# Double-buffering the scatter index tile and relaxing its reuse wait in the attention block's routing stage

A Trainium2 kernel in raw Bass, reviewed for correctness before it was run.

## The reference

~~~python
import numpy as np
import jax
import jax.numpy as jnp
def _softmax(x, axis=-1):
    return jax.nn.softmax(x, axis=axis)
def _gelu(x):
    return jax.nn.gelu(x, approximate=True)
def _silu(x):
    return jax.nn.silu(x)
def _sigmoid(x):
    return jax.nn.sigmoid(x)
def _layernorm(x, axis=-1, eps=1e-05):
    m = jnp.mean(x, axis=axis, keepdims=True)
    v = jnp.var(x, axis=axis, keepdims=True)
    return (x - m) / jnp.sqrt(v + eps)
def _scatter_add(tgt, idx, src, axis=0):
    return tgt.at[idx].add(src)
def _segment_sum(src, seg, n):
    return jax.ops.segment_sum(src, seg, n)
kernel_name = 'mk_seq_postln_d1_jaxref_r4_c0cd9e'
def setup_inputs(seed: int=0):
    np.random.seed(seed)
    _w = jnp.asarray
    def _L0_attn_setup():
        import jax, jax.numpy as jnp
        import numpy as np
        DIM = 256
        N_HEADS = 16
        HEAD_DIM = DIM // N_HEADS
        B, T = (2, 512)
        ROPE_THETA = 32.0
        EPS = 1e-06
        def precompute_freqs_1d(dim, seq_len, theta):
            freqs = theta ** (-jnp.arange(0, dim, 2, dtype=jnp.float32) / dim)
            t = jnp.arange(seq_len, dtype=jnp.float32)
            ang = t[:, None] * freqs[None, :]
            return (jnp.cos(ang), jnp.sin(ang))
        def _rms_norm(t, w):
            var = jnp.mean(t * t, axis=-1, keepdims=True)
            return t * jax.lax.rsqrt(var + EPS) * w
        def _rope(q, k, cos, sin):
            cos = cos[None, None]
            sin = sin[None, None]
            q1, q2 = jnp.split(q, 2, axis=-1)
            k1, k2 = jnp.split(k, 2, axis=-1)
            q_out = jnp.concatenate([q1 * cos - q2 * sin, q2 * cos + q1 * sin], axis=-1)
            k_out = jnp.concatenate([k1 * cos - k2 * sin, k2 * cos + k1 * sin], axis=-1)
            return (q_out, k_out)
        key = jax.random.key(seed)
        k1, k2, k3, k4, k5 = jax.random.split(key, 5)
        x = jax.random.normal(k1, (B, T, DIM), dtype=jnp.float32)
        w_qkv = jax.random.normal(k2, (3 * DIM, DIM), dtype=jnp.float32) * DIM ** (-0.5)
        w_proj = jax.random.normal(k3, (DIM, DIM), dtype=jnp.float32) * DIM ** (-0.5)
        q_norm_w = 1.0 + 0.1 * jax.random.normal(k4, (HEAD_DIM,), dtype=jnp.float32)
        k_norm_w = 1.0 + 0.1 * jax.random.normal(k5, (HEAD_DIM,), dtype=jnp.float32)
        return {'x': x, 'w_qkv': w_qkv, 'w_proj': w_proj, 'q_norm_w': q_norm_w, 'k_norm_w': k_norm_w}
    _L0_attn_in = _L0_attn_setup()
    def _L0_ffn_setup():
        import jax, jax.numpy as jnp
        import numpy as np
        D, H, O, E, TOPK = (256, 1024, 256, 8, 2)
        B, S = (4, 256)
        key = jax.random.key(seed)
        ks = jax.random.split(key, 12)
        std = 0.02
        return {'hidden_states': jax.random.normal(ks[0], (B, S, D), dtype=jnp.float32), 'norm_weight': jnp.ones((D,), dtype=jnp.float32), 'router_w': jax.random.normal(ks[1], (E, D), dtype=jnp.float32) * std, 'sw1': jax.random.normal(ks[2], (D, H), dtype=jnp.float32) * (1.0 / np.sqrt(D)), 'sb1': jnp.zeros((H,), dtype=jnp.float32), 'sw2': jax.random.normal(ks[3], (H, O), dtype=jnp.float32) * (1.0 / np.sqrt(H)), 'sb2': jnp.zeros((O,), dtype=jnp.float32), 'ew1': jax.random.normal(ks[4], (E, D, H), dtype=jnp.float32) * (1.0 / np.sqrt(D)), 'eb1': jnp.zeros((E, H), dtype=jnp.float32), 'ew2': jax.random.normal(ks[5], (E, H, O), dtype=jnp.float32) * (1.0 / np.sqrt(H)), 'eb2': jnp.zeros((E, O), dtype=jnp.float32)}
    _L0_ffn_in = _L0_ffn_setup()
    _d = {'L0_attn_x': _L0_attn_in['x'], 'L0_attn_w_qkv': _L0_attn_in['w_qkv'], 'L0_attn_w_proj': _L0_attn_in['w_proj'], 'L0_attn_q_norm_w': _L0_attn_in['q_norm_w'], 'L0_attn_k_norm_w': _L0_attn_in['k_norm_w'], 'L0_ffn_norm_weight': _L0_ffn_in['norm_weight'], 'L0_ffn_router_w': _L0_ffn_in['router_w'], 'L0_ffn_sw1': _L0_ffn_in['sw1'], 'L0_ffn_sb1': _L0_ffn_in['sb1'], 'L0_ffn_sw2': _L0_ffn_in['sw2'], 'L0_ffn_sb2': _L0_ffn_in['sb2'], 'L0_ffn_ew1': _L0_ffn_in['ew1'], 'L0_ffn_eb1': _L0_ffn_in['eb1'], 'L0_ffn_ew2': _L0_ffn_in['ew2'], 'L0_ffn_eb2': _L0_ffn_in['eb2']}
    _x0 = _d['L0_attn_x']
    _d['L0_attn_x'] = jax.random.normal(jax.random.fold_in(jax.random.key(seed), 1), (8, 512, 256), dtype=_x0.dtype)
    del _x0
    return _d
def reference(L0_attn_x, L0_attn_w_qkv, L0_attn_w_proj, L0_attn_q_norm_w, L0_attn_k_norm_w, L0_ffn_norm_weight, L0_ffn_router_w, L0_ffn_sw1, L0_ffn_sb1, L0_ffn_sw2, L0_ffn_sb2, L0_ffn_ew1, L0_ffn_eb1, L0_ffn_ew2, L0_ffn_eb2):
    def _L0_attn_ref(x, w_qkv, w_proj, q_norm_w, k_norm_w):
        import jax, jax.numpy as jnp
        import numpy as np
        DIM = 256
        N_HEADS = 16
        HEAD_DIM = DIM // N_HEADS
        B, T = (2, 512)
        ROPE_THETA = 32.0
        EPS = 1e-06
        def precompute_freqs_1d(dim, seq_len, theta):
            freqs = theta ** (-jnp.arange(0, dim, 2, dtype=jnp.float32) / dim)
            t = jnp.arange(seq_len, dtype=jnp.float32)
            ang = t[:, None] * freqs[None, :]
            return (jnp.cos(ang), jnp.sin(ang))
        def _rms_norm(t, w):
            var = jnp.mean(t * t, axis=-1, keepdims=True)
            return t * jax.lax.rsqrt(var + EPS) * w
        def _rope(q, k, cos, sin):
            cos = cos[None, None]
            sin = sin[None, None]
            q1, q2 = jnp.split(q, 2, axis=-1)
            k1, k2 = jnp.split(k, 2, axis=-1)
            q_out = jnp.concatenate([q1 * cos - q2 * sin, q2 * cos + q1 * sin], axis=-1)
            k_out = jnp.concatenate([k1 * cos - k2 * sin, k2 * cos + k1 * sin], axis=-1)
            return (q_out, k_out)
        Bc, Tc, C = x.shape
        scale = HEAD_DIM ** (-0.5)
        qkv = x @ w_qkv.T
        qkv = qkv.reshape(Bc, Tc, 3, N_HEADS, HEAD_DIM).transpose(2, 0, 3, 1, 4)
        q, k, v = (qkv[0], qkv[1], qkv[2])
        q = _rms_norm(q, q_norm_w)
        k = _rms_norm(k, k_norm_w)
        cos, sin = precompute_freqs_1d(HEAD_DIM, Tc, ROPE_THETA)
        q, k = _rope(q, k, cos, sin)
        attn = jnp.einsum('bhqd,bhkd->bhqk', q, k) * scale
        causal = jnp.triu(jnp.ones((Tc, Tc), dtype=bool), k=1)
        attn = jnp.where(causal, -jnp.inf, attn)
        attn = jax.nn.softmax(attn, axis=-1)
        out = jnp.einsum('bhqk,bhkd->bhqd', attn, v)
        out = out.transpose(0, 2, 1, 3).reshape(Bc, Tc, C)
        return out @ w_proj.T
    def _L0_ffn_ref(hidden_states, norm_weight, router_w, sw1, sb1, sw2, sb2, ew1, eb1, ew2, eb2):
        import jax, jax.numpy as jnp
        import numpy as np
        D, H, O, E, TOPK = (256, 1024, 256, 8, 2)
        B, S = (4, 256)
        b, s, d = hidden_states.shape
        var = jnp.mean(jnp.square(hidden_states), axis=-1, keepdims=True)
        normed = hidden_states * jax.lax.rsqrt(var + 1e-08) * norm_weight
        shared = jnp.maximum(normed @ sw1 + sb1, 0.0) @ sw2 + sb2
        flat = normed.reshape(-1, d)
        T = flat.shape[0]
        probs = jax.nn.sigmoid(flat @ router_w.T)
        scores, idx = jax.lax.top_k(probs, TOPK)
        w = scores / (jnp.sum(scores, axis=-1, keepdims=True) + 1e-06)
        comb = jnp.zeros((T, E), dtype=flat.dtype)
        comb = comb.at[jnp.arange(T)[:, None], idx].add(w)
        h = jnp.maximum(jnp.einsum('td,edh->teh', flat, ew1) + eb1[None, :, :], 0.0)
        eo = jnp.einsum('teh,eho->teo', h, ew2) + eb2[None, :, :]
        routed = jnp.einsum('teo,te->to', eo, comb)
        return shared + routed.reshape(b, s, -1)
    x = L0_attn_x
    x = _layernorm(x + _L0_attn_ref(x, L0_attn_w_qkv, L0_attn_w_proj, L0_attn_q_norm_w, L0_attn_k_norm_w), axis=-1)
    x = _layernorm(x + _L0_ffn_ref(x, L0_ffn_norm_weight, L0_ffn_router_w, L0_ffn_sw1, L0_ffn_sb1, L0_ffn_sw2, L0_ffn_sb2, L0_ffn_ew1, L0_ffn_eb1, L0_ffn_ew2, L0_ffn_eb2), axis=-1)
    return x
_drawn_inputs = setup_inputs
def setup_inputs(seed=0):
    import zlib
    import numpy as np
    out = dict(_drawn_inputs(seed))
    spreads = {'L0_ffn_norm_weight': (1.0, 0.2),
     'L0_ffn_sb1': (0.0, 0.1),
     'L0_ffn_sb2': (0.0, 0.1),
     'L0_ffn_eb1': (0.0, 0.1),
     'L0_ffn_eb2': (0.0, 0.1)}
    factors = {}
    for name, (base, spread) in spreads.items():
        noise = np.random.default_rng([zlib.crc32(name.encode()), seed]).standard_normal(out[name].shape)
        drawn = base * np.exp(spread * noise) if base else spread * noise
        out[name] = jnp.asarray(drawn.astype(out[name].dtype))
    for name, factor in factors.items():
        out[name] = (out[name] * factor).astype(out[name].dtype)
    return out
~~~

## The kernel before

This version passed the check below.

Parts that the change does not touch are left out, as marked.

~~~python
from contextlib import ExitStack
import numpy as np
import concourse.bass as bass
from concourse import mybir
ALU = mybir.AluOpType
ACT = mybir.ActivationFunctionType
AX = mybir.AxisListType
F32 = mybir.dt.float32
F16 = mybir.dt.float16
BF16 = mybir.dt.bfloat16
I32 = mybir.dt.int32
U32 = mybir.dt.uint32
P = 128
NB, T, D = 8, 512, 256
NH, HD = 16, 16
NT = T // P
DC = D // P
NTOK = NB * T
NTILE = NTOK // P
ROPE_THETA = 32.0
RMS_EPS = 1e-6
LN_EPS = 1e-5
FFN_EPS = 1e-8
ATT_SCALE = HD ** -0.5
WS = 16.0
RS = 64.0
SEG = (0, 640, 1024, 512)
PW = 1280
NE, H = 8, 1024
HC = H // P
SHARED = NE
TT = 256
REGION = NTOK + TT
TOPK = 2
N_SHARED = NTOK // TT
N_ROUTED = (TOPK * NTOK) // TT + NE - 1
N_TILES = N_ROUTED + N_SHARED
SPARE = NE * REGION
N_ROWS = SPARE + (NE - 1) * TT
N_CHUNKS = 4 * (NE + 1)
def rope_tables():
    freqs = np.float32(ROPE_THETA) ** (-np.arange(0, HD, 2, dtype=np.float32) / np.float32(HD))
    ang = np.arange(T, dtype=np.float32)[:, None] * freqs[None, :].astype(np.float32)
    return np.stack([np.cos(ang), np.sin(ang)], axis=1).astype(np.float32)
def pair(u):
    return slice(2 * u, 2 * u + 2)
# ... lines 47 to 49 left out
NPOS = 20
QK = (-28, -24, -20, -16)
ROPE = (-27, -23, -19, -15)
ROOT = (-21, -13)
QN = (-20, -18, -12, -10)
TR = (-14, -10, -6, -2)
V = (-12, 2)
AV = (6, 11, 16, 21)
NAT = (24, 26, 28, 30)
SPLIT_A = (27, 31)
AT = (32, 36)
PROJ = (34, 38)
NORMS = (35, 39)
XN_ROWS = (37, 41)
XN = (42, 48)
LG = (52,)
WEIGH = (54,)
RANK = (56,)
SCATTER = (58, 59, 61, 63)
STORE = (39, 43)
SPLIT_X = (-33,)
LOAD_XIN = (20,)
LOAD_XT = (-51,)
UNITS = tuple(range(NPOS))
CHUNK_AT, CHUNK_STEP = -17, 5
G_FIRST, G_LAST = -33, NPOS * (NB - 1) + 63
# ... lines 76 to 81 left out
BANKS = {
# ... lines 83 to 96 left out
NTH = bank_order()
def attention_block(nc, a, S, keep):
    with ExitStack() as ctx:
        def sb(name, shape, dt):
            return ctx.enter_context(nc.sbuf_tensor(name, shape, dt))
        def ps(name, cols):
            return ctx.enter_context(nc.psum_tensor(name, [P, cols], F32))
# ... lines 104 to 112 left out
        ones_h = sb("ones_h", [P, P], F16)
        iota_i = sb("iota_i", [P, 2, NE], I32)
        iota_e = sb("iota_e", [P, 2, NE], F32)
        nw = sb("nw", [P, 2, HD], F32)
# ... lines 117 to 122 left out
        mhalf = sb("mhalf", [P, NH], F32)
        io_i = sb("io_i", [P, N_ROUTED + N_SHARED], I32)
        xTf = sb("xTf", [P, DC, T], F32)
        xTh = sb("xTh", [P, 2, 2, DC, T], F16)
# ... lines 127 to 132 left out
        eps = sb("eps", [P, 1], F32)
        rn = sb("rn", [P, NT, 2 * NH], F32)
        qk_raw = sb("qk_raw", [P, 2, 2 * D], F32)
        rot = sb("rot", [P, 2 * D], F32)
        rsum = sb("rsum", [P, 2, 2 * D], F32)
        qn = sb("qn", [P, 2, 2 * D], F32)
        nat = sb("nat", [P, 2, 2, NH, 4 * HD], F16)
        stk = sb("stk", [P, 2, 2, NH // 2, T], F16)
        vst = sb("vst", [P, 2, NT, NH, 32], F32)
        prob = sb("prob", [P, 2, 4, PW], F32)
        raw = sb("raw", [P, 2, 4, T], F32)
        spent = iter(range(0, 8 * PW, PW))
        def scratch(rows, *shape):
            c = next(spent)
            n = int(np.prod(shape))
            assert n <= PW
            flat = prob[:].rearrange("p g h c -> p (g h c)")[0:rows, c:c + n]
            letters = "abc"[:len(shape)]
            return flat.rearrange(f"p ({' '.join(letters)}) -> p {' '.join(letters)}", **dict(zip(letters, shape)))
        ge = scratch(P, NE, N_SHARED)
        io_f = scratch(P, N_ROUTED + N_SHARED)
        cum = scratch(P, 3, NE)
        upto = scratch(P, 2, NE, NE)
        past = scratch(1, 2, N_ROUTED, NE)
        te = scratch(1, 4, N_ROUTED)
        trig = scratch(P, NT, 2, HD // 2)
        xin = sb("xin", [P, NT, D], F32)
        rcp = sb("rcp", [P, NT, NH], F32)
        an = sb("an", [P, 2, D], F32)
        anh = sb("anh", [P, NT, 2, D], F16)
        aT = sb("aT", [P, 2, 2, 4, P], F16)
        y0 = sb("y0", [P, NT, D], F32)
        st6 = sb("st6", [P, NT, 6], F32)
        mv = sb("mv", [P, NT, 2], F32)
        vv = sb("vv", [P, NT, 7], F32)
        xnf = sb("xnf", [P, 2, D], F32)
        xnh = sb("xnh", [P, 2, NT, 2, D], F16)
        xnT = sb("xnT", [P, 2, 2, 4, P], F16)
        lg = sb("lg", [P, NT, NE], F32)
        mx = sb("mx", [P, NT, 8], F32)
        ix = sb("ix", [P, NT, 8], U32)
        ixf = sb("ixf", [P, NT, 2], F32)
        oh = sb("oh", [P, NT, 2, NE], F32)
        mh = sb("mh", [P, NT, NE], F16)
        msum = keep["msum"]
        ex = sb("ex", [P, NT, 2], F32)
        pr = sb("pr", [P, NT, 2], F32)
        pr1 = sb("pr1", [P, NT, 2], F32)
        tot = sb("tot", [P, NT, 2], F32)
        sl = sb("sl", [P, NT, NE], F32)
        slm = sb("slm", [P, NT, 2, NE], F32)
        sl_i = sb("sl_i", [P, NT, 2], I32)
        slots = (ps("slot0", 1024), ps("slot1", 1024))
        pv_bank = ps("pv_bank", T)
        ma = ps("ma", T)
        mb = ps("mb", T)
        mc = ps("mc", T)
        def steps(step):
            for g in range(G_FIRST, G_LAST + 1):
                step(g)
        with nc.Block() as block:
            @block.sync
            def _(sp):
                w = 3 * D
                def load_xT(b):
                    sp.dma_start(xTf[:], a["xT"][b * D:(b + 1) * D, :].rearrange("(c p) t -> p c t", p=P)
                                 ).then_inc(S("xT_loaded"), 16)
                def load_chunk(k):
                    sp.dma_start(chunk[k % 2], a["w_all"][k * P:(k + 1) * P, :]).then_inc(S(f"chunk_in{k % 2}"), 16)
                sp.dma_start(stage[:, :, 0:w], a["wqkvT"].rearrange("(c p) n -> p c n", p=P)).then_inc(S("wqkv_in"), 16)
                load_xT(0)
                sp.dma_start(trig[:], a["trig"].rearrange("(t p) s f -> p t s f", p=P)).then_inc(S("rope_loaded"), 16)
                sp.dma_start(nw[:, 0, :], a["qnw"].partition_broadcast(P)).then_inc(S("rope_loaded"), 16)
                sp.dma_start(nw[:, 1, :], a["knw"].partition_broadcast(P)).then_inc(S("rope_loaded"), 16)
                sp.dma_start(stage[:, :, w:w + D], a["wprojT"].rearrange("(c p) n -> p c n", p=P)).then_inc(S("wproj_in"), 16)
                sp.dma_start(stage[:, :, w + D:], a["routT"].rearrange("(c p) n -> p c n", p=P)).then_inc(S("wproj_in"), 16)
                sp.dma_start(ffn_nw[:], a["ffn_nw"].partition_broadcast(P)).then_inc(S("c_loaded"), 16)
                sp.wait_ge(S("xT_lo"), 1)
                load_xT(1)
                sp.wait_ge(S("zeros_made"), 1)
                for k in range(NE - 1):
                    sp.dma_start(a["xg_rows"][SPARE + k * TT:SPARE + (k + 1) * TT, :].rearrange("(p j) d -> p j d", j=2),
                                 zeros_h[:].broadcast_to([P, 2, 2 * D])).then_inc(S("spare_zeroed"), 16)
                sp.wait_ge(S("w_lo"), 3)
                load_chunk(0)
                load_chunk(1)
                def store_rows(c, u):
                    rows = slice(c * T + u * 2 * P, c * T + (u + 1) * 2 * P)
                    sp.wait_ge(S("x1_done"), 4 * c + 2 * u + 2)
                    sp.dma_start(a["resid"][rows, :].rearrange("(t p) d -> p t d", p=P),
                                 y0[:, pair(u), :]).then_inc(S(f"x1_stored{u}"), 16)
                    sp.wait_ge(S("xn_lo"), 2 * c + u + 1)
                    sp.dma_start(a["xn_rows"][rows, :].rearrange("(t p) d -> p t d", p=P),
                                 xnh[:, c % 2, pair(u), :, :].rearrange("p t h d -> p t (h d)")).then_inc(S(f"xn_stored{u}"), 16)
                def step(g):
                    for c, u in due(STORE, g):
                        store_rows(c, u)
                    for k in chunk_due(g - 2):
                        sp.wait_ge(S("chunk_lo"), k + 1)
                        sp.dma_start(a["w_split"][k * P:(k + 1) * P, :], chunk_hl[:, k % 2, :]
                                     ).then_inc(S(f"chunk_stored{k % 2}"), 16)
                        if k + 2 < N_CHUNKS:
                            load_chunk(k + 2)
# ... lines 236 to 246 left out
                for e in range(NE):
                    row = sp.value_load(keep["ends"][0:1, e:e + 1], min_val=0, max_val=SPARE - TT)
                    sp.dma_start(a["xg_rows"][bass.ds(row, TT), :].rearrange("(p j) d -> p j d", j=2),
                                 zeros_h[:].broadcast_to([P, 2, 2 * D])).then_inc(S("ends_zeroed"), 16)
                sp.wait_ge(S("ends_zeroed"), 16 * NE)
# ... lines 252 to 257 left out
            def _(pool):
# ... lines 259 to 275 left out
                pool.wait_ge(S("made"), 12)
                pool.tensor_copy(ident_b[:], ident_f[:]).then_inc(S("const_ready"), 1)
                pool.tensor_copy(ident_h[:], ident_f[:]).then_inc(S("const_ready"), 1)
                hh = HD // 2
                def swap(n):
                    t = n % NT
                    if n == 0:
                        pool.wait_ge(S("rope_made"), 8)
                    pool.wait_ge(S("qk_copied"), n + 1)
                    if n >= 2:
                        pool.wait_ge(S("qn_done"), n - 1)
                    q4 = qk_raw[:, n % 2, :].rearrange("p (k h d) -> p k h d", k=2, d=HD)
                    r1 = rsum[:, n % 2, :].rearrange("p (k h d) -> p k h d", k=2, d=HD)
                    pool.tensor_tensor(r1[:, :, :, 0:hh], q4[:, :, :, hh:HD],
                                       stab[:, t, :, 0:hh].unsqueeze(2).broadcast_to([P, 2, NH, hh]),
                                       ALU.mult).then_inc(S("swap_done"), 1)
                    pool.tensor_tensor(r1[:, :, :, hh:HD], q4[:, :, :, 0:hh],
                                       stab[:, t, :, hh:HD].unsqueeze(2).broadcast_to([P, 2, NH, hh]),
                                       ALU.mult).then_inc(S("swap_done"), 1)
                def nat_high(n):
                    pool.wait_ge(S("qn_done"), n + 1)
                    if n >= 2:
                        pool.wait_ge(S("tk_done"), n - 1)
                    pool.tensor_copy(nat[:, n % 2, :, :, 0:HD].rearrange("p k h d -> p (k h) d"),
                                     qn[:, n % 2, :].rearrange("p (h d) -> p h d", d=HD)).then_inc(S("nat_hi"), 1)
                def nat_twice(n):
                    pool.wait_ge(S("nat_lo"), n + 1)
                    q, k = nat[:, n % 2, 0], nat[:, n % 2, 1]
                    pool.tensor_copy(q[:, :, 2 * HD:4 * HD], q[:, :, 0:2 * HD]).then_inc(S("nat_ready"), 1)
                    pool.tensor_copy(k[:, :, 2 * HD:4 * HD].rearrange("p h (s d) -> p h s d", s=2),
                                     k[:, :, 0:2 * HD].rearrange("p h (s d) -> p h s d", s=2)[:, :, ::-1, :]
                                     ).then_inc(S("nat_ready"), 1)
                def norms(c, u):
                    k = 2 * c + u + 1
                    v = [vv[:, pair(u), i] for i in range(6)]
                    pool.wait_ge(S("var_ready"), k)
                    pool.tensor_tensor(v[1], v[0], mhalf[:, 0:2], ALU.pow).then_inc(S("rstd"), 1)
                    pool.wait_ge(S("rstd"), k)
                    pool.wait_ge(S("mean_neg"), k)
                    pool.tensor_tensor(vv[:, pair(u), 6], v[1], mv[:, pair(u), 0], ALU.mult).then_inc(S("shift_made"), 1)
                    pool.tensor_tensor(v[2], v[1], v[1], ALU.mult).then_inc(S("rstd_sq"), 1)
                    pool.wait_ge(S("rstd_sq"), k)
                    pool.tensor_tensor(v[3], v[2], mv[:, pair(u), 1], ALU.mult).then_inc(S("msq"), 1)
                    pool.wait_ge(S("msq"), k)
                    pool.tensor_scalar(v[4], v[3], FFN_EPS, None, ALU.add).then_inc(S("msq_eps"), 1)
                    pool.wait_ge(S("msq_eps"), k)
                    pool.tensor_tensor(v[5], v[4], mhalf[:, 0:2], ALU.pow).then_inc(S("norms_ready"), 1)
                def scatter(c, t):
                    pool.wait_ge(S("slots_ready"), c + 1)
                    for k in range(TOPK):
                        pool.indirect_dma_start(
                            a["xg_rows"], bass.IndirectOffsetOnAxis(ap=sl_i[:, t, k:k + 1], axis=0),
                            xnh[:, c % 2, t, :, :].rearrange("p h d -> p (h d)"), None).then_inc(S("scattered"), 16)
                def shifted(c, u):
                    for t in (2 * u, 2 * u + 1):
                        pool.wait_ge(S("norms_ready"), 2 * c + u + 1)
                        pool.wait_ge(S("shift_made"), 2 * c + u + 1)
                        pool.tensor_scalar(y0[:, t, :], y0[:, t, :], vv[:, t, 1:2], vv[:, t, 6:7], ALU.mult, ALU.add
                                           ).then_inc(S("x1_done"), 1)
                def step(g):
                    for c, t in due(QN, g - 3):
                        nat_twice(4 * c + t)
                    for c, t in due(QN, g - 1):
                        nat_high(4 * c + t)
                    for c, t in due(ROPE, g):
                        swap(4 * c + t)
                    for c, u in due(NORMS, g):
                        norms(c, u)
                        shifted(c, u)
                    for c, t in due(SCATTER, g):
                        scatter(c, t)
                steps(step)
                pool.wait_ge(S("scattered"), 16 * TOPK * NTILE)
            @block.scalar
            def _(act):
                nc.scalar.preload_act_table_set("natural_log_exp_and_others")
                w = 3 * D
                act.wait_ge(S("wqkv_in"), 16)
                act.activation(wqkv[:, 0, :, :], stage[:, :, 0:w], ACT.Copy, scale=WS).then_inc(S("w_hi"), 1)
                act.wait_ge(S("xT_loaded"), 16)
                act.activation(xTh[:, 0, 0, :, :], xTf[:, :, :], ACT.Copy).then_inc(S("xT_hi"), 1)
                act.wait_ge(S("wproj_in"), 32)
                act.activation(wproj[:, 0, :, :], stage[:, :, w:w + D], ACT.Copy, scale=WS).then_inc(S("w_hi"), 1)
                act.activation(wrout[:, 0, :, :], stage[:, :, w + D:], ACT.Copy, scale=RS).then_inc(S("w_hi"), 1)
                act.wait_ge(S("vst_one"), 1)
                act.wait_ge(S("eps_made"), 1)
                def exps(b, p):
                    g, u = p // 5, p % 5
                    s = 4 * b + g
                    act.wait_ge(S("unit_ready"), 20 * b + p + 1)
                    if u == 0 and s >= 2:
                        act.wait_ge(S("pv_done"), s - 1)
                    pp = prob[:, g % 2]
                    slot = slots[p % 2]
                    r = slice(2 * (u // 2), 2 * (u // 2) + 2)
                    if u in (0, 2):
                        dst, src = pp[:, r, 0:512], slot[:, :].rearrange("p (x q) -> p x q", x=2)
                    elif u in (1, 3):
                        dst, src = pp[:, r, 512:1024], slot[:, :].rearrange("p (x q) -> p x q", x=2)
                    else:
                        dst = pp[:, :, 1024:PW].rearrange("p (i x) q -> p i x q", x=2)
                        src = slot[:, :].rearrange("p (x i q) -> p i x q", x=2, i=2)
                    act.activation(dst, src, ACT.Exp, scale=ATT_SCALE).then_inc(S("exp_done"), 1)
# ... lines 379 to 447 left out
            def _(dve):
# ... lines 449 to 551 left out
                    dve.tensor_scalar(mv[:, pair(u), 0], mv[:, pair(u), 0], -1.0, None, ALU.mult
                                      ).then_inc(S("mean_neg"), 1)
                def normalised(c, u):
                    k = 2 * c + u + 1
                    if c >= 2:
                        dve.wait_ge(S(f"xn_stored{u}"), 16 * (c - 1))
                        dve.wait_ge(S("scattered"), 16 * TOPK * NT * (c - 1))
                    for t in (2 * u, 2 * u + 1):
                        dve.wait_ge(S("x1_done"), 4 * c + t + 1)
                        dve.scalar_tensor_tensor(xnf[:, t % 2, :], y0[:, t, :], vv[:, t, 5:6], ffn_nw[:],
                                                 ALU.mult, ALU.mult).then_inc(S("xnf_done"), 1)
                    dve.wait_ge(S("xnf_done"), 4 * c + 2 * u + 2)
                    then(dve.tensor_copy(xnh[:, c % 2, pair(u), 0, :], xnf[:]), "xn_hi", k)
                    then(dve.tensor_tensor(xnh[:, c % 2, pair(u), 1, :], xnf[:], xnh[:, c % 2, pair(u), 0, :],
                                           ALU.subtract), "xn_lo", k)
                def chosen(c):
                    dve.wait_ge(S("lg_done"), c + 1)
                    then(dve.tensor_scalar(lg[:].rearrange("p t e -> p (t e)"), mc[:, 0:NT * NE], 1.0 / RS, None, ALU.mult),
                         "mc_free", NTH["lg", c, 0] + 1)
                    for t in range(NT):
                        dve.max(mx[:, t, :], lg[:, t, :]).then_inc(S("top_ready"), 1)
                    for t in range(NT):
                        dve.wait_ge(S("top_ready"), 4 * c + t + 1)
                        dve.max_index(ix[:, t, :], mx[:, t, :], lg[:, t, :]).then_inc(S("ix_done"), 1)
                    dve.wait_ge(S("ix_done"), 4 * c + 4)
                    then(dve.tensor_copy(ixf[:], ix[:, :, 0:2]), "ixf_done", c + 1)
                    then(dve.tensor_tensor(oh[:].rearrange("p t k e -> p (t k) e"),
                                           iota_e[:, 0, :].unsqueeze(1).broadcast_to([P, 2 * NT, NE]),
                                           ixf[:].rearrange("p t k -> p (t k)").unsqueeze(2)
                                           .broadcast_to([P, 2 * NT, NE]), ALU.is_equal), "oh_done", c + 1)
                    dve.tensor_tensor(mh[:], oh[:, :, 0, :], oh[:, :, 1, :], ALU.add).then_inc(S("mh_ready"), 1)
                def weighed(c):
                    dve.wait_ge(S("ex_ready"), c + 1)
                    then(dve.tensor_scalar(pr1[:], ex[:], 1.0, None, ALU.add), "sig_den", c + 1)
                    then(dve.reciprocal(pr[:], pr1[:]), "sig", c + 1)
                    then(dve.scalar_tensor_tensor(tot[:, :, 0:1], pr[:, :, 0:1], 1e-6, pr[:, :, 1:2],
                                                  ALU.add, ALU.add), "sig_sum", c + 1)
                    then(dve.reciprocal(tot[:, :, 1:2], tot[:, :, 0:1]), "sig_rcp", c + 1)
                    dve.tensor_tensor(keep["weights"][:, c * 2 * NT:(c + 1) * 2 * NT].rearrange("p (t k) -> p t k", k=2),
                                      pr[:], tot[:, :, 1:2].broadcast_to([P, NT, 2]), ALU.mult).then_inc(S("kept"), 1)
                def ranked(c):
                    dve.wait_ge(S("rank_done"), c + 1)
                    then(dve.tensor_tensor(sl[:], mc[:, 0:NT * NE].rearrange("p (t e) -> p t e", e=NE),
                                           iota_e[:, 1, :].unsqueeze(1).broadcast_to([P, NT, NE]), ALU.add),
                         "mc_free", NTH["rank", c, 0] + 1)
                    dve.tensor_tensor(msum[:], msum[:], mh[:], ALU.add).then_inc(S("msum_done"), 1)
                    then(dve.tensor_tensor(slm[:], oh[:], sl[:].unsqueeze(2).broadcast_to([P, NT, 2, NE]), ALU.mult),
                         "slm_done", c + 1)
                    slots_f = keep["slots"][:, c * 2 * NT:(c + 1) * 2 * NT]
                    then(dve.tensor_reduce(slots_f.rearrange("p (t k) -> p t k", k=2), slm[:], AX.X, ALU.add),
                         "slf_done", c + 1)
                    if c >= 1:
                        dve.wait_ge(S("scattered"), 16 * TOPK * NT * c)
                    dve.tensor_copy(sl_i[:].rearrange("p t k -> p (t k)"), slots_f).then_inc(S("slots_ready"), 1)
                    dve.wait_ge(S("msum_done"), c + 2)
                def step(g):
                    for c, t in due(TR, g):
                        if c >= 2:
                            dve.wait_ge(S("unit_ready"), 20 * (c - 1))
                        dve.wait_ge(S("tk_done"), 4 * c + t + 1)
                        dve.tensor_copy(stk[:, c % 2, 1, :, t * P:(t + 1) * P],
                                        mc[:, :].bitcast(F16).rearrange("p (k t) -> p k t", k=8)
                                        ).then_inc(S("mc_free"), 1)
                    for c, t in due(NAT, g):
                        averaged(c, t)
                    for c, u in due(SPLIT_A, g):
                        split_attended(c, u)
                    for c, u in due(PROJ, g):
                        added(c, u)
                    for c, t in due(QN, g - 2):
                        nat_low(c, t)
                    for c, u in due((QN[0], QN[2]), g):
                        refined(c, u)
                    for c, t in due(QN, g):
                        normed(c, t)
                    for c, t in due(ROPE, g - 1):
                        summed(c, t)
                    for c, t in due(ROPE, g):
                        rope(c, t)
                    for c, u in due(XN_ROWS, g):
                        normalised(c, u)
                    for c, _ in due(LG, g):
                        chosen(c)
                    for c, _ in due(WEIGH, g):
                        weighed(c)
                    for c, _ in due(RANK, g):
                        ranked(c)
                    for c, _ in due(SPLIT_X, g - 1):
                        if c >= 1:
                            dve.wait_ge(S("xT_hi"), c + 1)
                            dve.tensor_tensor(xTh[:, c % 2, 1, :, :], xTf[:, :, :], xTh[:, c % 2, 0, :, :],
                                              ALU.subtract).then_inc(S("xT_lo"), 1)
                    for k in chunk_due(g - 1):
                        dve.wait_ge(S("chunk_hi"), k + 1)
                        dve.scalar_tensor_tensor(chunk_hl[:, k % 2, H:2 * H], chunk[k % 2], WS, chunk_hl[:, k % 2, 0:H],
                                                 ALU.mult, ALU.subtract).then_inc(S("chunk_lo"), 1)
                steps(step)
                dve.wait_ge(S("pv_done"), 4 * NB)
                then(dve.tensor_copy(io_f, io_i[:]), "io_f_made", 1)
                then(dve.tensor_tensor(upto[:, 0], io_f[:, 0:NE].unsqueeze(2).broadcast_to([P, NE, NE]),
                                       io_f[:, 0:NE].unsqueeze(1).broadcast_to([P, NE, NE]), ALU.is_ge), "upto_made", 1)
                dve.wait_ge(S("counted"), 1)
                then(dve.tensor_copy(cum[:, 0, :], ma[:, 0:NE]), "tb", 1)
                dve.tensor_tensor(keep["ends"][:], cum[0:1, 0, :], iota_e[0:1, 1, :], ALU.add).then_inc(S("ends_ready"), 1)
                then(dve.tensor_tensor(ge, cum[:, 0, :].unsqueeze(2).broadcast_to([P, NE, N_SHARED]),
# ... lines 657 to 821 left out
CH = H
EW = 4 * 2 * CH
R_LAST = N_ROUTED - 1
assert N_ROUTED % 2 == 1 and N_SHARED % 2 == 0
def expert_block(nc, a, S, keep):
    with ExitStack() as ctx:
        def sb(name, shape, dt):
            return ctx.enter_context(nc.sbuf_tensor(name, shape, dt))
        def ps(name, cols):
            return ctx.enter_context(nc.psum_tensor(name, [P, cols], F32))
# ... lines 832 to 840 left out
        yrow = sb("yrow", [P, 2, 2 * NTILE], F32)
        yidx = sb("yidx", [P, 2, 2, TOPK], I32)
        yk = sb("yk", [P, 2, TOPK, 2, D], F32)
        rs = sb("rs", [P, 2, 2, D], F32)
        acc = sb("acc", [P, 2, 2, D], F32)
# ... lines 846 to 872 left out
        with nc.Block() as block:
            @block.gpsimd
            def _(pool):
                pool.memset(half[:], -0.5).then_inc(S("half_made"), 1)
                def gather_routed(h, par):
                    wait_apart(pool, S, "yidx_ready", h * 2 + par - R_LAST)
                    for k in range(TOPK):
                        for j in range(2):
                            pool.indirect_dma_start(yk[:, par, k, j, :], None, a["y_rows"],
                                                    bass.IndirectOffsetOnAxis(ap=yidx[:, par, j, k:k + 1], axis=0)
                                                    ).then_inc(S(f"y_gathered{par}"), 16)
                def biased(h, par):
# ... lines 885 to 911 left out
            def _(sp):
# ... lines 913 to 924 left out
                def load_shared(h, par):
                    tok = (h * 2 + par - N_ROUTED) * TT
                    wait_apart(sp, S, "tr_done", h * 2 + par - 1)
                    sp.dma_start(xg[:, par, :, :], a["xn_rows"][bass.ds(tok, TT), :].rearrange("(j p) d -> p j d", p=P)
                                 ).then_inc(S(f"rows_in{par}"), 16)
                def load_rest(h, par):
                    tok = (h * 2 + par - N_ROUTED) * TT
                    if not isinstance(h, int) or h > first(par):
                        wait_apart(sp, S, "routed_added", h * 2 + par - R_LAST - 2)
                    sp.dma_start(rs[:, par, :, :], a["resid"][bass.ds(tok, TT), :].rearrange("(j p) d -> p j d", p=P)
                                 ).then_inc(S(f"res_in{par}"), 16)
                def store(h, par):
                    tok = (h * 2 + par - N_ROUTED) * TT
                    wait_apart(sp, S, "out_ready", h * 2 + par - R_LAST)
                    sp.dma_start(a["out"][bass.ds(tok, TT), :].rearrange("(j p) d -> p j d", p=P), ob[:, par, :, :]
                                 ).then_inc(S(f"out_stored{par}"), 16)
                h0, h1 = R_LAST // 2, N_TILES // 2
# ... lines 942 to 964 left out
            def _(act):
                def load_rows(h, par):
                    row = act.value_load(tab[0:1, 1, bass.ds(h * 2 + par, 1)], min_val=0, max_val=N_ROWS - TT)
                    if not isinstance(h, int) or h >= 1:
                        act.wait_ge(S("tr_done"), h * 2 + par - 1)
                    act.dma_start(xg[:, par, :, :], a["xg_rows"][bass.ds(row, TT), :].rearrange("(p j) d -> p j d", j=2)
                                  ).then_inc(S(f"gathered{par}"), 16)
                def store(h, par):
                    i = h * 2 + par
                    act.wait_ge(S("y_ready"), i + 1)
                    act.dma_start(a["y_rows"][bass.ds(i * TT, TT), :].rearrange("(p j) d -> p j d", j=2), yb[:, par, :, :]
                                  ).then_inc(S(f"y_stored{par}"), 16)
                def hidden(h, par):
                    i = h * 2 + par
                    e = act.value_load(tab[0:1, 0, bass.ds(i, 1)], min_val=0, max_val=NE)
                    if not isinstance(h, int) or h >= 1:
                        act.wait_ge(S("h_lo"), i * 2)
# ... lines 982 to 984 left out
                    for c in range(HC):
                        if c % 2 == 0:
                            act.wait_ge(S("h_done"), i * (HC // 2) + c // 2 + 1)
                        act.activation(hf[:, c, :], hb[c // 2][:, (c % 2) * TT:(c % 2) * TT + TT], ACT.Relu,
                                       bias=b1[:, bass.ds(e * HC + c, 1)], scale=1.0 / WS).then_inc(S("relu_done"), 1)
                        if c % (HC // 2) == HC // 2 - 1:
                            cs = slice(c + 1 - HC // 2, c + 1)
# ... lines 992 to 1011 left out
            def _(dve):
# ... lines 1013 to 1036 left out
                def output(h, par):
                    i = h * 2 + par
                    dve.wait_ge(S("y_done"), i + 1)
                    if not isinstance(h, int) or h >= 1:
                        dve.wait_ge(S(f"y_stored{par}"), h * 16)
                    e = dve.value_load(tab[0:1, 0, bass.ds(i, 1)], min_val=0, max_val=NE)
                    dve.scalar_tensor_tensor(yb[:, par], ybank[par][:, :].rearrange("p (j d) -> p j d", j=2), 1.0 / WS,
                                             b2bc[:, bass.ds(e * D, D)].unsqueeze(1).broadcast_to([P, 2, D]),
                                             ALU.mult, ALU.add).then_inc(S("y_ready"), 1)
                def pick(h, par):
                    s = h * 2 + par - N_ROUTED
                    dve.tensor_copy(yidx[:, par, :, :].rearrange("p j k -> p (j k)"),
                                    keep["rows"][:, bass.ds(s * 2 * TOPK, 2 * TOPK)]).then_inc(S("yidx_ready"), 1)
                def add_routed(h, par):
                    n = h * 2 + par - R_LAST
                    r = h - first(par) + 1
                    dve.wait_ge(S(f"y_gathered{par}"), r * (2 * TOPK * 16))
                    dve.wait_ge(S(f"res_biased{par}"), r)
                    for k in range(TOPK):
                        for j in range(2):
                            w = keep["weights"][:, bass.ds((n - 1) * 2 * TOPK + j * TOPK + k, 1)]
                            dve.scalar_tensor_tensor(acc[:, par, j, :], yk[:, par, k, j, :], w,
                                                     (rs if k == 0 else acc)[:, par, j, :],
# ... lines 1060 to 1107 left out
            def _(pe):
# ... lines 1109 to 1121 left out
                PIECES = ((0, 0), (0, 1), (1, 0))
                def weights(e, chunk, w, col, n):
                    return wts[:, bass.ds(e * EW + (chunk * 2 * CH + w * CH + col), n)]
                def hidden(h, par):
                    i = h * 2 + par
                    e = pe.value_load(tab[0:1, 0, bass.ds(i, 1)], min_val=0, max_val=NE)
                    pe.wait_ge(S("experts_in"), e + 1)
                    pe.wait_ge(S("xgT_ready"), i + 1)
# ... lines 1130 to 1141 left out
                def output(h, par):
                    i = h * 2 + par
                    e = pe.value_load(tab[0:1, 0, bass.ds(i, 1)], min_val=0, max_val=NE)
                    pe.wait_ge(S("h_lo"), (i + 1) * 2)
                    if not isinstance(h, int) or h >= 1:
# ... lines 1147 to 1167 left out
def layer(nc, a):
    with ExitStack() as ctx:
        named = {}
        def S(name):
            if name not in named:
                named[name] = ctx.enter_context(nc.semaphore(name))
            return named[name]
        keep = {
            "slots": ctx.enter_context(nc.sbuf_tensor("keep_slots", [P, 2 * NTILE], F32)),
            "rows": ctx.enter_context(nc.sbuf_tensor("keep_rows", [P, 2 * NTILE], I32)),
            "weights": ctx.enter_context(nc.sbuf_tensor("keep_weights", [P, 2 * NTILE], F32)),
            "msum": ctx.enter_context(nc.sbuf_tensor("keep_msum", [P, NT, NE], F16)),
            "tab": ctx.enter_context(nc.sbuf_tensor("keep_tab", [1, 2, N_TILES], I32)),
            "ends": ctx.enter_context(nc.sbuf_tensor("keep_ends", [1, NE], I32)),
            "shift": ctx.enter_context(nc.sbuf_tensor("keep_shift", [P, NE], F32)),
            "ident": ctx.enter_context(nc.sbuf_tensor("keep_ident", [P, P], F16)),
# ... lines 1184 to 1186 left out
def kernel(**inputs):
# ... lines 1188 to 1190 left out
    v = {k.replace("L0_", ""): np.asarray(x) for k, x in inputs.items()}
    cat = lambda routed, shared: np.concatenate([v[routed], v[shared][None]], axis=0)
    w1 = cat("ffn_ew1", "ffn_sw1").reshape(NE + 1, DC, P, H)
    w2 = cat("ffn_ew2", "ffn_sw2").reshape(NE + 1, 2, HC // 2, P, D).transpose(0, 1, 3, 2, 4).reshape(NE + 1, 2, P, H)
    arrays = {
# ... lines 1196 to 1202 left out
        "routT": v["ffn_router_w"].T,
        "w_all": np.concatenate([w1, w2], axis=1).reshape(N_CHUNKS * P, H),
        "b1": cat("ffn_eb1", "ffn_sb1").reshape(NE + 1, HC, P).transpose(2, 0, 1).reshape(P, (NE + 1) * HC),
        "b2all": cat("ffn_eb2", "ffn_sb2"),
# ... lines 1207 to 1210 left out
    a = {k: nc.dram_tensor("in_" + k, x.shape, _mybir.dt.from_np(x.dtype), kind="ExternalInput").ap()
         for k, x in arrays.items()}
    for name, shape, dt in (("xn_rows", (NTOK, 2 * D), F16), ("resid", (NTOK, D), F32),
                            ("xg_rows", (N_ROWS, 2 * D), F16), ("y_rows", (N_ROUTED * TT, D), F32), ("w_split", (N_CHUNKS * P, 2 * H), F16)):
        a[name] = nc.dram_tensor(name, shape, dt, kind="Internal").ap()
    a["out"] = nc.dram_tensor("out", (NTOK, D), F32, kind="ExternalOutput").ap()
# ... lines 1217 to 1220 left out
~~~

## The change

The int32 row indices that drive the indirect scatter into `xg_rows` get two slots selected by `c % 2`, like the `xnh` rows that the same scatter reads. `ranked(c)` then only has to know that the scatters of batch `c - 2` have finished before it overwrites its slot, so the DVE need not wait for the scatters of batch `c - 1`. The aim is to take the DMA completion latency of one batch off the path to the next batch's `slots_ready`.

~~~diff
--- before.py
+++ after.py
@@ -180,9 +180,9 @@
         pr1 = sb("pr1", [P, NT, 2], F32)
         tot = sb("tot", [P, NT, 2], F32)
         sl = sb("sl", [P, NT, NE], F32)
         slm = sb("slm", [P, NT, 2, NE], F32)
-        sl_i = sb("sl_i", [P, NT, 2], I32)
+        sl_i = sb("sl_i", [P, 2, NT, 2], I32)
         slots = (ps("slot0", 1024), ps("slot1", 1024))
         pv_bank = ps("pv_bank", T)
         ma = ps("ma", T)
         mb = ps("mb", T)
@@ -323,9 +323,9 @@
                 def scatter(c, t):
                     pool.wait_ge(S("slots_ready"), c + 1)
                     for k in range(TOPK):
                         pool.indirect_dma_start(
-                            a["xg_rows"], bass.IndirectOffsetOnAxis(ap=sl_i[:, t, k:k + 1], axis=0),
+                            a["xg_rows"], bass.IndirectOffsetOnAxis(ap=sl_i[:, c % 2, t, k:k + 1], axis=0),
                             xnh[:, c % 2, t, :, :].rearrange("p h d -> p (h d)"), None).then_inc(S("scattered"), 16)
                 def shifted(c, u):
                     for t in (2 * u, 2 * u + 1):
                         pool.wait_ge(S("norms_ready"), 2 * c + u + 1)
@@ -599,11 +599,11 @@
                          "slm_done", c + 1)
                     slots_f = keep["slots"][:, c * 2 * NT:(c + 1) * 2 * NT]
                     then(dve.tensor_reduce(slots_f.rearrange("p (t k) -> p t k", k=2), slm[:], AX.X, ALU.add),
                          "slf_done", c + 1)
-                    if c >= 1:
-                        dve.wait_ge(S("scattered"), 16 * TOPK * NT * c)
-                    dve.tensor_copy(sl_i[:].rearrange("p t k -> p (t k)"), slots_f).then_inc(S("slots_ready"), 1)
+                    if c >= 2:
+                        dve.wait_ge(S("scattered"), 16 * TOPK * NT * (c - 1))
+                    dve.tensor_copy(sl_i[:, c % 2].rearrange("p t k -> p (t k)"), slots_f).then_inc(S("slots_ready"), 1)
                     dve.wait_ge(S("msum_done"), c + 2)
                 def step(g):
                     for c, t in due(TR, g):
                         if c >= 2:
~~~

## The check

The check is the build for the chip, then a run in the instruction-level simulator with its race detector on. The run must end, and the outputs must be finite and agree with the reference within bounds. The ways it can end:

A. it passes
B. a data race: two accesses to the same memory (SBUF, PSUM or DRAM) that nothing orders, a PSUM bank conflict among them
C. a semaphore race: a wait that different increments can meet, or an increment or clear that is not ordered with a wait and can change what the wait sees
D. deadlock or hang: instructions wait on each other for ever, whether the build finds the cycle, the simulator stops, or the run times out
E. NaN or inf turns up in an output or on the way
F. wrong values: finite, but they differ from the reference by more than the check allows
G. a read of memory that was never written or still holds another tile's data, or an access out of bounds
H. the build refuses the kernel: no space, an operand or instruction that the hardware rules do not allow, or a check of the builder such as low-precision accumulation
I. the chip stops the program with an error

## The review, before the run

**Shapes and space.** `sl_i` becomes `[P, 2, NT, 2]`, 32 bytes more per partition. The write `sl_i[:, c % 2].rearrange("p t k -> p (t k)")` yields [P, 8], matching `slots_f`. The offset operand `sl_i[:, c % 2, t, k:k + 1]` is still [P, 1]. Writer and reader use the same parity. Safe.

**Index written before read.** `pool.wait_ge(S("slots_ready"), c + 1)` follows the DVE copy, one increment per batch. Safe.

**Totals.** Each batch issues 8 scatters of 16, so 128 increments. The final wait `16 * TOPK * NTILE` = 1024 equals 8 × 128. No wait asks for more than will arrive, and `ranked(c)` waits only on scatters already released. No deadlock.

**DRAM destinations.** Scatters of one batch were already unordered among themselves and go to distinct rows. Having two batches in flight adds no new kind of overlap.

**The semaphore `scattered`.** It is a single counter for all batches. In the old code `ranked(c)` waited for `128 * c` before it posted `slots_ready`. Batch c's scatters therefore could not be issued until every scatter of batches 0..c-1 had landed. Only one batch was ever in flight, and each multiple of 128 named one exact set of DMAs.

The new code removes that gate. `ranked(1)` has no wait on `scattered`, and `ranked(c)` waits only for `128 * (c - 1)`. Batches c-1 and c can now be outstanding together on the same counter.

Two DVE waits use it: the new one in `ranked`, and the untouched one in `normalised`, `dve.wait_ge(S("scattered"), 16 * TOPK * NT * (c - 1))`.

Trace c = 2, taking `due` as `20*c + position`:
- Pool issues batch 0's scatters at g = 58, 59, 61, 63.
- `ranked(1)` runs on DVE at g = 76 and posts `slots_ready` = 2 with no wait on `scattered`.
- `normalised(2, 0)` runs on DVE at g = 77 and waits for 128.
- `scatter(1, 0)` runs on Pool at g = 78, gated only by `slots_ready` ≥ 2. It adds 32 through two DMAs.

The g numbers synchronise nothing across engines. `norms(2, 1)` at g = 79 needs DVE work from g = 78, so it holds `scatter(1, 1)` behind the g = 77 wait. Nothing visible holds `scatter(1, 0)` there. Pool's earlier work, `norms(2, 0)` at 75 and `swap(5, 1)` at 77, needs only earlier DVE and ScalarE results.

So 128 can be met by 96 increments of batch 0 plus 32 of batch 1, with two batch 0 DMAs unfinished. At `normalised(2, 1)` (g = 81) and `ranked(2)` (g = 96) more of batch 1 can be counted.

Program order on the Pool queue does not rescue this. The Trainium skill's page "DMA: Bandwidth & Descriptors" says DMAs through one engine or queue do not finish in order. It says that two in flight on one semaphore can satisfy a wait before the first has landed, and it prescribes a semaphore per in-flight slot.

Several other semaphores in this kernel follow that rule: `chunk_in{k % 2}`, `y_gathered{par}`, `gathered{par}`. `scattered` did not, which was allowed only by the removed wait.

**What the wait protects.** It guards the reuse of `xnh[:, c % 2]` and `sl_i[:, c % 2]`, both read by batch c-2's scatters. If it is met early, those tiles are overwritten under a live DMA. In simulated time batch 0 should be long finished, so values should stay right. The fault is one of ordering, and the ambiguous count is its root. The data race follows from it.

**Numerics and banks.** Unchanged. `mc_free`, `msum_done` and the matmul accumulation groups are untouched.

**Least trusted place:** the shared `scattered` counter at the `128 * (c - 1)` waits in `normalised` and `ranked`. The change would pass only if the detector treats completions on the Pool queue as ordered.

Chances: A 17%, B 10%, C 67%, D 1%, E 0.5%, F 2%, G 1%, H 1%, I 0.5%.

Forecast: C

## The result

The version failed with a semaphore race.

~~~text
SemaphoreRace: Pool (I-740) increments semaphore 143:scattered from 128 to 144 and is not ordered after DVE (I-3016)'s wait for it >= 128, which can be met by Pool (I-636) (incremented it to 16), Pool (I-639) (incremented it to 32), Pool (I-661) (incremented it to 48), Pool (I-664) (incremented it to 64), Pool (I-675) (incremented it to 80), Pool (I-678) (incremented it to 96), Pool (I-688) (incremented it to 112), Pool (I-691) (incremented it to 128) and also by Pool (I-639) (incremented it to 32), Pool (I-661) (incremented it to 48), Pool (I-664) (incremented it to 64), Pool (I-675) (incremented it to 80), Pool (I-678) (incremented it to 96), Pool (I-688) (incremented it to 112), Pool (I-691) (incremented it to 128) and this update: on hardware the wait may pass after either.
~~~

## The repair

A later version passed the same check. Against the failing version:

~~~diff
--- before.py
+++ after.py
@@ -319,19 +319,19 @@
                     pool.wait_ge(S("msq"), k)
                     pool.tensor_scalar(v[4], v[3], FFN_EPS, None, ALU.add).then_inc(S("msq_eps"), 1)
                     pool.wait_ge(S("msq_eps"), k)
                     pool.tensor_tensor(v[5], v[4], mhalf[:, 0:2], ALU.pow).then_inc(S("norms_ready"), 1)
                 def scatter(c, t):
                     pool.wait_ge(S("slots_ready"), c + 1)
                     for k in range(TOPK):
                         pool.indirect_dma_start(
                             a["xg_rows"], bass.IndirectOffsetOnAxis(ap=sl_i[:, c % 2, t, k:k + 1], axis=0),
-                            xnh[:, c % 2, t, :, :].rearrange("p h d -> p (h d)"), None).then_inc(S("scattered"), 16)
+                            xnh[:, c % 2, t, :, :].rearrange("p h d -> p (h d)"), None).then_inc(S(f"scattered{c % 2}"), 16)
                 def shifted(c, u):
                     for t in (2 * u, 2 * u + 1):
                         pool.wait_ge(S("norms_ready"), 2 * c + u + 1)
                         pool.wait_ge(S("shift_made"), 2 * c + u + 1)
                         pool.tensor_scalar(y0[:, t, :], y0[:, t, :], vv[:, t, 1:2], vv[:, t, 6:7], ALU.mult, ALU.add
                                            ).then_inc(S("x1_done"), 1)
                 def step(g):
                     for c, t in due(QN, g - 3):
                         nat_twice(4 * c + t)
@@ -339,19 +339,20 @@
                         nat_high(4 * c + t)
                     for c, t in due(ROPE, g):
                         swap(4 * c + t)
                     for c, u in due(NORMS, g):
                         norms(c, u)
                         shifted(c, u)
                     for c, t in due(SCATTER, g):
                         scatter(c, t)
                 steps(step)
-                pool.wait_ge(S("scattered"), 16 * TOPK * NTILE)
+                for u in range(2):
+                    pool.wait_ge(S(f"scattered{u}"), 16 * TOPK * NTILE // 2)
             @block.scalar
             def _(act):
                 nc.scalar.preload_act_table_set("natural_log_exp_and_others")
                 w = 3 * D
                 act.wait_ge(S("wqkv_in"), 16)
                 act.activation(wqkv[:, 0, :, :], stage[:, :, 0:w], ACT.Copy, scale=WS).then_inc(S("w_hi"), 1)
                 act.wait_ge(S("xT_loaded"), 16)
                 act.activation(xTh[:, 0, 0, :, :], xTf[:, :, :], ACT.Copy).then_inc(S("xT_hi"), 1)
                 act.wait_ge(S("wproj_in"), 32)
@@ -549,19 +550,19 @@
                     dve.wait_ge(S("mv_done"), 4 * c + 2 * u + 2)
                     dve.tensor_scalar(vv[:, pair(u), 0], mv[:, pair(u), 1], LN_EPS, None, ALU.add
                                       ).then_inc(S("var_ready"), 1)
                     dve.tensor_scalar(mv[:, pair(u), 0], mv[:, pair(u), 0], -1.0, None, ALU.mult
                                       ).then_inc(S("mean_neg"), 1)
                 def normalised(c, u):
                     k = 2 * c + u + 1
                     if c >= 2:
                         dve.wait_ge(S(f"xn_stored{u}"), 16 * (c - 1))
-                        dve.wait_ge(S("scattered"), 16 * TOPK * NT * (c - 1))
+                        dve.wait_ge(S(f"scattered{c % 2}"), 16 * TOPK * NT * (c // 2))
                     for t in (2 * u, 2 * u + 1):
                         dve.wait_ge(S("x1_done"), 4 * c + t + 1)
                         dve.scalar_tensor_tensor(xnf[:, t % 2, :], y0[:, t, :], vv[:, t, 5:6], ffn_nw[:],
                                                  ALU.mult, ALU.mult).then_inc(S("xnf_done"), 1)
                     dve.wait_ge(S("xnf_done"), 4 * c + 2 * u + 2)
                     then(dve.tensor_copy(xnh[:, c % 2, pair(u), 0, :], xnf[:]), "xn_hi", k)
                     then(dve.tensor_tensor(xnh[:, c % 2, pair(u), 1, :], xnf[:], xnh[:, c % 2, pair(u), 0, :],
                                            ALU.subtract), "xn_lo", k)
                 def chosen(c):
@@ -595,19 +596,19 @@
                                            iota_e[:, 1, :].unsqueeze(1).broadcast_to([P, NT, NE]), ALU.add),
                          "mc_free", NTH["rank", c, 0] + 1)
                     dve.tensor_tensor(msum[:], msum[:], mh[:], ALU.add).then_inc(S("msum_done"), 1)
                     then(dve.tensor_tensor(slm[:], oh[:], sl[:].unsqueeze(2).broadcast_to([P, NT, 2, NE]), ALU.mult),
                          "slm_done", c + 1)
                     slots_f = keep["slots"][:, c * 2 * NT:(c + 1) * 2 * NT]
                     then(dve.tensor_reduce(slots_f.rearrange("p (t k) -> p t k", k=2), slm[:], AX.X, ALU.add),
                          "slf_done", c + 1)
                     if c >= 2:
-                        dve.wait_ge(S("scattered"), 16 * TOPK * NT * (c - 1))
+                        dve.wait_ge(S(f"scattered{c % 2}"), 16 * TOPK * NT * (c // 2))
                     dve.tensor_copy(sl_i[:, c % 2].rearrange("p t k -> p (t k)"), slots_f).then_inc(S("slots_ready"), 1)
                     dve.wait_ge(S("msum_done"), c + 2)
                 def step(g):
                     for c, t in due(TR, g):
                         if c >= 2:
                             dve.wait_ge(S("unit_ready"), 20 * (c - 1))
                         dve.wait_ge(S("tk_done"), 4 * c + t + 1)
                         dve.tensor_copy(stk[:, c % 2, 1, :, t * P:(t + 1) * P],
                                         mc[:, :].bitcast(F16).rearrange("p (k t) -> p k t", k=8)
~~~

## Which parts matter

Each of these was run through the same check:

- only the part of the repair at lines 328 to 328 (from `xnh[:, c % 2, t, :, :].rearrange("p h d -> p (h d)"), None).then_inc(S`) of the failing version: deadlocked ("DeadlockException: Deadlock detected! / simulate(): machine quiescent with 6 timeline(s) still parked — deadlock: /   core 0 I-164: parked on SemWait { wait: SyncWait { sync_type: semaphore, id: 117, ant_name: Some("xn_lo"), wait_mode: sem_ge_imm, wait_value: Some(5), wait_reg: None }, receive_overhead_ns: 0 }")
- only the part of the repair at lines 558 to 558 (from `dve.wait_ge(S("scattered"), 16 * TOPK * NT * (c - 1))`) of the failing version: deadlocked ("DeadlockException: Deadlock detected! / simulate(): machine quiescent with 6 timeline(s) still parked — deadlock: /   core 0 I-164: parked on SemWait { wait: SyncWait { sync_type: semaphore, id: 117, ant_name: Some("xn_lo"), wait_mode: sem_ge_imm, wait_value: Some(5), wait_reg: None }, receive_overhead_ns: 0 }")
- the repair without its part at lines 328 to 328 (from `xnh[:, c % 2, t, :, :].rearrange("p h d -> p (h d)"), None).then_inc(S`) of the failing version: deadlocked ("DeadlockException: Deadlock detected! / simulate(): machine quiescent with 6 timeline(s) still parked — deadlock: /   core 0 I-164: parked on SemWait { wait: SyncWait { sync_type: semaphore, id: 117, ant_name: Some("xn_lo"), wait_mode: sem_ge_imm, wait_value: Some(5), wait_reg: None }, receive_overhead_ns: 0 }")
- the repair without its part at lines 348 to 348 (from `pool.wait_ge(S("scattered"), 16 * TOPK * NTILE)`) of the failing version: deadlocked ("DeadlockException: Deadlock detected! / simulate(): machine quiescent with 5 timeline(s) still parked — deadlock: /   core 0 I-7736: parked on SemWait { wait: SyncWait { sync_type: semaphore, id: 145, ant_name: Some("scattered"), wait_mode: sem_ge_imm, wait_value: Some(1024), wait_reg: None }, receive_overhead_ns: 8 }")
- the repair without its part at lines 558 to 558 (from `dve.wait_ge(S("scattered"), 16 * TOPK * NT * (c - 1))`) of the failing version: deadlocked ("DeadlockException: Deadlock detected! / simulate(): machine quiescent with 6 timeline(s) still parked — deadlock: /   core 0 I-164: parked on SemWait { wait: SyncWait { sync_type: semaphore, id: 117, ant_name: Some("xn_lo"), wait_mode: sem_ge_imm, wait_value: Some(5), wait_reg: None }, receive_overhead_ns: 0 }")
- the repair without its part at lines 604 to 604 (from `dve.wait_ge(S("scattered"), 16 * TOPK * NT * (c - 1))`) of the failing version: deadlocked ("DeadlockException: Deadlock detected! / simulate(): machine quiescent with 9 timeline(s) still parked — deadlock: /   core 0 I-188: parked on SemWait { wait: SyncWait { sync_type: semaphore, id: 117, ant_name: Some("xn_lo"), wait_mode: sem_ge_imm, wait_value: Some(7), wait_reg: None }, receive_overhead_ns: 0 }")

## Why

**The fault.** All scatters increment one semaphore: `None).then_inc(S("scattered"), 16)`. Each call of `scatter(c, t)` issues `TOPK` = 2 DMAs and a batch has `NT` = 4 tiles, so a batch adds 8 × 16 = 128.

Before the change, `ranked(c)` waited for `16 * TOPK * NT * c` before posting `slots_ready`, and `scatter(c, t)` begins with `pool.wait_ge(S("slots_ready"), c + 1)`. No DMA of batch c could be issued until all DMAs of earlier batches had been counted. A count of 128 could only mean batch 0.

The change replaces this with `if c >= 2:` and a count of `c - 1` batches. `ranked(1)` now posts `slots_ready` without waiting on `scattered`, so batch 1 can scatter while batch 0 is unfinished.

**The message.** The eight updates it lists run from 16 to 128. By count these are batch 0: I-636 is its first DMA and I-691 its eighth. I-740 takes the count from 128 to 144, so it is the ninth DMA, the first of batch 1, in `scatter(1, 0)`.

DVE's wait for 128 can be met by the eight, giving 8 × 16 = 128. It can also be met by the last seven plus I-740, giving 7 × 16 + 16 = 128 with I-636 still outstanding. Nothing orders I-740 after that wait.

Waits for 128 occur at c = 2, in `normalised(2, u)` and in `ranked(2)`. The message does not say which one I-3016 belongs to. The wait in `normalised` was not edited; it lost the guard that `ranked` had given it.

**The repair.** The increment becomes `S(f"scattered{c % 2}")`, and both DVE waits become `scattered{c % 2}` with `16 * TOPK * NT * (c // 2)`.

Before batch c there are exactly c // 2 batches of its parity. Batch c itself cannot scatter until `ranked(c)` posts `slots_ready`, which comes after both waits. The wait can therefore be met only by the full set of earlier same-parity DMAs. This cures the fault and does more than silence the checker, and batches c-1 and c may still overlap.

The final Pool wait becomes 512 on each semaphore, half of 1024. It is needed by the renaming, but it does not itself remove the ambiguity.

**The runs of parts.** Every partial version deadlocked, because some wait was left on a semaphore that nothing increments far enough.

- With only the increment renamed, only the wait in `normalised` renamed, or all but one of those two, DVE reaches its wait in `normalised(2, 0)` before the subtraction that increments `xn_lo`. SP then stands at `xn_lo` >= 5, which is 2·2 + 0 + 1. SP waits for DVE, and DVE waits for a count that never arrives.
- Without the part at line 604, the printed parked wait is `xn_lo` >= 7, the value of `normalised(3, 0)`. At 20 positions per batch, `ranked(2)` falls at 96 and `normalised(3, 0)` at 97, so DVE stops in `ranked(2)` first.
- Without the part at line 348, Pool's last wait for `scattered` >= 1024 is never met.

These runs show that the parts must move together. They do not show which DVE wait raced, nor whether both did.

The two-slot `sl_i` indexing stays in the repaired version and is not the fault. Restoring the old wait for all c earlier batches beside the two slots should also order the counts, at the cost of the overlap; not run.

## On a chip

It could do harm on a chip. The skill page "DMA: Bandwidth & Descriptors" says that two DMAs in flight on one semaphore can satisfy a wait before the first has landed, and reports stale data seen on trn2; here DVE could then overwrite `xnh` or `sl_i` under a scatter still reading them. That needs a scatter of batch c-2 to lag until DVE works on batch c, and no chip run is shown.

## The review in hindsight

The forecast and the cause were right. The deciding step was to ask what the removed wait had been doing for the whole counter: "Only one batch was ever in flight, and each multiple of 128 named one exact set of DMAs." From there the review followed the counter to the unedited wait in `normalised` as well as the edited one, and found `scatter(1, 0)` gated only by `slots_ready`.

The tool's alternative differs a little. The review gave 96 increments of batch 0 plus 32 of batch 1; the message gives 112 plus 16, with a single batch 0 DMA, I-636, missing. One update of batch 1 is enough, so the second DMA need not be argued.

The review worked the case through `normalised(2, 0)` and also named `ranked(2)`; the message does not say which of the waits I-3016 is. Its closing doubt, that completions on the Pool queue might count as ordered, is answered by the message: the checker lets I-740 count ahead of I-636, although both are Pool DMAs.

## What to carry to other kernels

When a change lets a second batch of DMAs start before the first has finished, recount every wait on their shared semaphore, the unedited ones included: ask of each wait for N whether another mix of the increments that can have been issued by then also reaches N while a DMA that the wait stands for is unfinished, and whether an earlier wait already rules that out. Where DMAs on both slots of a double-buffered tile can be in flight, give each slot its own semaphore as well, with waits counted per slot. Move the increment, every wait and the final drain to the new names together; here each partial renaming that was run deadlocked.
